# A change to a kernel

A Trainium2 kernel in raw Bass. Each change is traced through the code before it is run; then its result is given, and at the end why.

## The inputs

From the reference program:

~~~python
kernel_name = 'mk_adaln_attn_ffn_d2_seqx_r8_2a09cc'
~~~

The reference program's inputs, by name, type and shape:

~~~text
x: float32 [32, 32, 256]
itok_B_1_198: int32 [32]
itok_B_0_7: int32 [32]
cond_1: float32 [32, 1]
itok_Bx257_0_4111: int32 [32, 257]
itok_B_37_3939: int32 [32]
L0_cond_weights: float32 [200, 32, 32]
L0_attn_ln_g: float32 [256]
L0_attn_ln_b: float32 [256]
L0_attn_Wq: float32 [256, 256]
L0_attn_bq: float32 [256]
L0_attn_Wk: float32 [256, 256]
L0_attn_bk: float32 [256]
L0_attn_Wv: float32 [256, 256]
L0_attn_bv: float32 [256]
L0_attn_Wo: float32 [256, 256]
L0_attn_bo: float32 [256]
L0_cond2_Wg: float32 [256, 1024]
L0_cond2_Wu: float32 [256, 1024]
L0_cond2_Wd: float32 [1024, 256]
L0_cond2_Ag: float32 [8, 256, 16]
L0_cond2_Bg: float32 [8, 16, 1024]
L0_cond2_Au: float32 [8, 256, 16]
L0_cond2_Bu: float32 [8, 16, 1024]
L0_cond2_Ad: float32 [8, 1024, 16]
L0_cond2_Bd: float32 [8, 16, 256]
L0_ffn_w_gate: float32 [1024, 256]
L0_ffn_w_up: float32 [1024, 256]
L0_ffn_w_down: float32 [256, 1024]
L1_cond_Wq: float32 [256, 256]
L1_cond_Wk: float32 [256, 256]
L1_cond_Wv: float32 [256, 256]
L1_cond_Wo: float32 [256, 256]
L1_attn_Wq: float32 [256, 256]
L1_attn_Wk: float32 [256, 256]
L1_attn_Wv: float32 [256, 256]
L1_attn_Wo: float32 [256, 256]
L1_attn_bank_weights: float32 [16, 4]
L1_attn_memories: float32 [4, 16, 16, 16]
L1_attn_memory_norms: float32 [4, 16, 16]
L1_cond2_Wq: float32 [256, 256]
L1_cond2_Wk: float32 [128, 256]
L1_cond2_Wv: float32 [128, 256]
L1_cond2_Wo: float32 [256, 256]
L1_cond2_q_norm_scale: float32 [32]
L1_cond2_k_norm_scale: float32 [32]
L1_cond2_k_blocks: float32 [4112, 4, 16, 32]
L1_cond2_v_blocks: float32 [4112, 4, 16, 32]
L1_ffn_Wr: float32 [16, 256]
L1_ffn_bias: float32 [16]
L1_ffn_Wg: float32 [16, 256, 128]
L1_ffn_Wu: float32 [16, 256, 128]
L1_ffn_Wd: float32 [16, 128, 256]
L1_ffn_sWg: float32 [256, 128]
L1_ffn_sWu: float32 [256, 128]
L1_ffn_sWd: float32 [128, 256]
~~~

## The kernel

This version passes the check below. Parts that the changes do not touch are left out, as marked.

~~~python
from contextlib import ExitStack
import numpy as np
import concourse.bass as bass
from concourse import mybir
F32 = mybir.dt.float32
I32 = mybir.dt.int32
U32 = mybir.dt.uint32
ALU = mybir.AluOpType
ACT = mybir.ActivationFunctionType
AXX = mybir.AxisListType.X
P = 128
B, S, D = 32, 32, 256
T = B * S
KC = D // P
NT = T // P
HALF = T // 2
NH, HD = 16, 16
HID = 1024
NAD, RANK = 8, 16
NBANK = 4
NE = 16
GRP, PHD = 4, 32
BLK, WIN, NSLOT = 16, 128, 257
NKEY = WIN + S
NU = (NKEY + BLK - 1) // BLK + 1
KVROWS = 16 * NSLOT * BLK
NGT = B + B * S // P
NWR = 3
NEG = -1.0e30
BIG = float(2 ** 17)
STEP = float(2 ** 100)
PI = float(np.pi)
def constants():
    p = np.arange(P)
    c = {}
    c["ident"] = np.eye(P, dtype=np.float32)
    m = np.where(np.arange(S)[None, :] > (p % S)[:, None], NEG, 0.0).astype(np.float32)
    c["causal"] = np.tile(m, (1, NH))
    c["parity"] = ((p[:, None] // HD) % 2 == np.arange(2)[None, :]).astype(np.float32)
    c["adapter"] = (p[:, None] // RANK).astype(np.float32)
    c["quad"] = (p[:, None] // 32 == np.arange(4)[None, :]).astype(np.float32)
    j = np.arange(NKEY)[None, :]
    t = (p % S)[:, None]
    c["band"] = np.where((j >= t) & (j <= t + WIN - 1), 0.0, NEG).astype(np.float32)
    c["jstep"] = np.broadcast_to(j.astype(np.float32) * np.float32(STEP), (P, NKEY))
    c["tok"] = t.astype(np.float32)
    half = PHD // 2
    inv = np.float32(1.0) / np.float32(10000.0) ** (np.arange(half, dtype=np.float32) / np.float32(half))
    c["inv"] = np.broadcast_to(inv.astype(np.float32)[None, :], (P, half))
    c["ones"] = np.ones((P, P), np.float32)
    c["e16"] = np.broadcast_to(np.arange(NE, dtype=np.float32)[None, :], (P, NE))
    sel = np.zeros((P, NBANK, KC, P), np.float32)
    for n in range(NBANK):
        for h in range(NH):
            cc, r = divmod(h * HD, P)
            sel[n * NH + h, n, cc, r:r + HD] = 1.0
    c["slots"] = np.broadcast_to(np.arange(NSLOT, dtype=np.float32)[None, :], (P, NSLOT))
    c["jnum"] = np.broadcast_to(j.astype(np.float32), (P, NKEY))
    c["unum"] = np.broadcast_to(np.arange(NU, dtype=np.float32)[None, :], (P, NU))
    c["seqeq"] = (p[:, None] == np.arange(B)[None, :]).astype(np.float32)
    c["seqmod"] = (p[:, None] % 4 == np.arange(4)[None, :]).astype(np.float32)
    c["seqdiv"] = (p[:, None] // 4 == np.arange(B // 4)[None, :]).astype(np.float32)
    c["seq32"] = (p[:, None] * 32).astype(np.float32)
    c["wslot"] = np.broadcast_to((16.0 * np.arange(7, 10)).astype(np.float32)[None, :], (P, 3))
    c["chan"] = t.astype(np.float32)
    c["sel"] = sel.reshape(P, NBANK * KC * P)
    return c
def chunks(w):
    k = w.shape[0] // P
    return w.reshape(k, P, -1).transpose(1, 0, 2).reshape(P, -1)
def rows(v):
    return np.broadcast_to(v.reshape(1, -1), (P, v.size))
def layout(i):
    f = {}
    x = i["x"]
    f["x_tok"] = chunks(x.reshape(T, D))
    f["x_feat"] = chunks(x.reshape(T, D).T)
    f["mix_table"] = i["L0_cond_weights"].reshape(-1, 32)
    small = dict(constants())
    small["ln_g"], small["ln_b"] = chunks(i["L0_attn_ln_g"][:, None]), chunks(i["L0_attn_ln_b"][:, None])
    for n in ("bq", "bk", "bo"):
        small[n] = chunks(i["L0_attn_" + n][:, None])
    small["bv"] = rows(i["L0_attn_bv"])
    small["temp"] = np.repeat(i["cond_1"].reshape(B // 4, 4), 32, axis=1).T
    small["qscale"], small["kscale"] = rows(i["L1_cond2_q_norm_scale"]), rows(i["L1_cond2_k_norm_scale"])
    small["rbias"] = rows(i["L1_ffn_bias"])
    bw = i["L1_attn_bank_weights"]
    z = np.zeros((P, NBANK), np.float32)
    z[:64] = np.tile(bw, (NBANK, 1))
    small["bw_all"] = z
    z = np.zeros((P, 1), np.float32)
    z[:64, 0] = bw.T.reshape(-1)
    small["bw_own"] = z
    nrm = i["L1_attn_memory_norms"]
    z = np.zeros((P, NH * HD), np.float32)
    z[:64] = np.repeat(nrm.reshape(NBANK, -1), NH, axis=0)
    small["norm_all"] = z
    at, cols = {}, []
    n = 0
    for k, v in small.items():
        at[k] = (n, n + v.shape[1])
        n += v.shape[1]
        cols.append(v)
    f["small"] = np.concatenate(cols, axis=1)
    ints = [np.repeat(i["itok_B_1_198"].reshape(B // 4, 4), 32, axis=1).T,
            np.repeat(i["itok_B_37_3939"].reshape(B // 4, 4), 32, axis=1).T,
            rows(i["itok_B_0_7"])]
    pad = np.zeros((P, 1 + B + NSLOT), i["itok_B_37_3939"].dtype)
    pad[:B, 0] = i["itok_B_37_3939"]
    pad[:, 1:1 + B] = rows(i["itok_B_37_3939"])
    pad[:B, 1 + B:] = i["itok_Bx257_0_4111"]
    f["ints"] = np.concatenate(ints + [pad], axis=1)
    f["wA"] = np.concatenate([chunks(i["L0_attn_" + n]) for n in ("Wq", "Wk", "Wv", "Wo")], axis=1)
    f["wB"] = np.concatenate([chunks(i["L1_cond_" + n].T) for n in ("Wq", "Wk", "Wv", "Wo")], axis=1)
    ad = i["L0_cond2_Ag"], i["L0_cond2_Au"], i["L0_cond2_Ad"]
    ag, au, adn = [chunks(a.transpose(1, 0, 2).reshape(a.shape[1], -1)) for a in ad]
    bg, bu, bd = [i["L0_cond2_" + n].reshape(NAD * RANK, -1) for n in ("Bg", "Bu", "Bd")]
    f["wF"] = np.concatenate([ag, au, chunks(i["L0_cond2_Wg"]), chunks(i["L0_cond2_Wu"]), bg, bu,
                              chunks(i["L0_cond2_Wd"]), adn, bd], axis=1)
    f["wG"] = np.concatenate([chunks(i["L0_ffn_w_gate"].T), chunks(i["L0_ffn_w_up"].T),
                              chunks(i["L0_ffn_w_down"].T)], axis=1)
    mem = i["L1_attn_memories"]
    bdm = np.zeros((P, NBANK, KC, P), np.float32)
    nrc = np.zeros((P, KC, NBANK * NH), np.float32)
    for h in range(NH):
        c, r = divmod(h * HD, P)
        bdm[r:r + HD, :, c, r:r + HD] = mem[:, h].transpose(1, 0, 2)
        nrc[r:r + HD, c, h::NH] = nrm[:, h].T
    f["wL"] = np.concatenate([chunks(i["L1_attn_Wq"].T), chunks(i["L1_attn_Wo"].T),
                              bdm.reshape(P, -1), nrc.reshape(P, -1)], axis=1)
    wq = i["L1_cond2_Wq"].reshape(GRP, 2, PHD, D).transpose(1, 0, 2, 3).reshape(D, D)
    wo = i["L1_cond2_Wo"].reshape(D, GRP, 2, PHD).transpose(0, 2, 1, 3).reshape(D, D)
    proj = np.concatenate([wq, i["L1_cond2_Wk"], i["L1_cond2_Wv"]], axis=0).T
    f["wP"] = np.concatenate([chunks(proj), chunks(wo.T)], axis=1)
    kv = [i["L1_cond2_" + n].transpose(0, 2, 1, 3).reshape(KVROWS, GRP * PHD) for n in ("k_blocks", "v_blocks")]
    f["cache"] = np.concatenate(kv, axis=1)
    gate = np.concatenate([i["L1_ffn_Wg"].transpose(1, 0, 2).reshape(D, -1), i["L1_ffn_sWg"]], axis=1)
    up = np.concatenate([i["L1_ffn_Wu"].transpose(1, 0, 2).reshape(D, -1), i["L1_ffn_sWu"]], axis=1)
    down = np.concatenate([i["L1_ffn_Wd"].reshape(-1, D), i["L1_ffn_sWd"]], axis=0)
    f["wR"] = chunks(i["L1_ffn_Wr"].T)
    f["wE"] = np.concatenate([chunks(gate), chunks(up), chunks(down)], axis=1)
    return f, at
def program(nc, small_at, x_tok_d, x_feat_d, mix_table, small_d, ints_d, wA_d, wB_d, wF_d, wG_d, wL_d, wP_d,
            cache, wR_d, wE_d, out):
    new_kv = nc.dram_tensor("new_kv", [T, 2 * P], F32).ap()
    route_d = nc.dram_tensor("route", [NE, T], F32).ap()
    with ExitStack() as ctx:
        sems = {}
        def sem(name):
            if name not in sems:
                sems[name] = ctx.enter_context(nc.semaphore(name))
            return sems[name]
        def sb(name, cols, dt=F32):
            return ctx.enter_context(nc.sbuf_tensor(name, [P, cols], dt))
        small = sb("small", small_d.shape[1])
        ints = sb("ints", ints_d.shape[1], I32)
        xT = sb("xT", KC * T)[:, :].rearrange("p (c t) -> p c t", c=KC)
        wbig = sb("wbig", wF_d.shape[1] + wG_d.shape[1])
        wmid = sb("wmid", wA_d.shape[1] + wB_d.shape[1] + wL_d.shape[1])
        wpage = wbig[:, wE_d.shape[1]:wE_d.shape[1] + wP_d.shape[1]]
        wrt = sb("wrt", wR_d.shape[1])
        work = sb("work", 21504)
        prep = sb("prep", 2048)
        prepi = sb("prepi", 640, I32)
        ps = ctx.enter_context(nc.psum_tensor("ps", [P, 8, 512], F32))
        def const(name):
            a, b = small_at[name]
            return small[:, a:b]
        def cut(t, at, n):
            return t[:, at:at + n]
        ident = const("ident")
        xnT = cut(work, 0, 2048).rearrange("p (c t) -> p c t", c=KC)
        attT = xnT
        yT = cut(work, 2048, 2048).rearrange("p (c t) -> p c t", c=KC)
        kpar = cut(work, 4096, 4096).rearrange("p (c a t) -> p c a t", c=KC, a=2)
        qT = cut(work, 8192, 2048).rearrange("p (c t) -> p c t", c=KC)
        scor = cut(work, 10240, 1536).rearrange("p (r x) -> p r x", r=3)
        prob = cut(work, 11776, 1536).rearrange("p (r x) -> p r x", r=3)
        vpar = cut(work, 13312, 4096).rearrange("p (g a h d) -> p g a h d", g=NT, a=2, h=8)
        pdiag = cut(work, 17408, 4096).rearrange("p (r h q) -> p r h q", r=2, h=NH)
        x_tok = cut(work, 4096, 2048).rearrange("p (g f) -> p g f", g=NT)
        xn_tok = cut(work, 6144, 2048).rearrange("p (g f) -> p g f", g=NT)
        mix_w = cut(work, 8192, 256).rearrange("p (g f) -> p g f", g=NT)
        at = [0]
        def small_buf(n):
            at[0] += n
            return cut(prep, at[0] - n, n)
        stats = small_buf(NT * 6).rearrange("p (g s) -> p g s", g=NT)
        meanvar = small_buf(NT * 2).rearrange("p (g s) -> p g s", g=NT)
        rstd = small_buf(NT)
        ati = [0]
        def int_buf(n):
            ati[0] += n
            return cut(prepi, ati[0] - n, n)
        mix_rows = int_buf(NT)
        admask = small_buf(B)
        temps = small_buf(NT)
        amax = small_buf(NT * NH).rearrange("p (g h) -> p g h", g=NT)
        asum = small_buf(NT * NH).rearrange("p (g h) -> p g h", g=NT)
        arec = small_buf(NT * NH).rearrange("p (g h) -> p g h", g=NT)
        cosb = small_buf(NT * 16).rearrange("p (g f) -> p g f", g=NT)
        sinb = small_buf(NT * 16).rearrange("p (g f) -> p g f", g=NT)
        key_row = small_buf(NGT)
        key_rowi = int_buf(NGT)
        new_row = small_buf(NGT)
        new_rowi = int_buf(NGT)
        thr = small_buf(B)
        coef = small_buf(1)
        rms = small_buf(NT * 12)
        ang = small_buf(NT * 16)
        angk = small_buf(NT * 16)
        angc = small_buf(NT * 16)
        tokpos = small_buf(NT)
        gated = cut(work, 4096, 1024).rearrange("p (r x) -> p r x", r=2)
        hid = cut(work, 5120, 1536).rearrange("p (r x) -> p r x", r=3)
        zlow = cut(work, 6656, 2048).rearrange("p (m t) -> p m t", m=2)
        zdown = cut(work, 8704, 512)
        rawact = cut(work, 6656, 1024).rearrange("p (r x) -> p r x", r=2)
        share = cut(work, 7680, 2048).rearrange("p (r x) -> p r x", r=4)
        class Attention:
            def __init__(self, tag, inp, w_at, in_ready, load, biased, out_to):
                self.tag, self.inp, self.in_ready, self.load, self.biased, self.out_to = (
                    tag, inp, in_ready, load, biased, out_to)
                w = cut(wmid, w_at, 2048).rearrange("p (m c o) -> p m c o", m=4, c=KC)
                self.wq, self.wk, self.wv, self.wo = [w[:, m] for m in range(4)]
            def s(self, name):
                return sem(self.tag + "_" + name)
            def tensor(self, pe):
                s, inp = self.s, self.inp
                pe.wait_ge(sem(self.load), 16)
                pe.wait_ge(sem(self.in_ready[0]), self.in_ready[1])
                for c in range(KC):
                    for n in range(2):
                        for k in range(KC):
                            mm = nc.tensor.matmul(ps[:, 2 * c + n, :], self.wk[:, k, c * P:(c + 1) * P],
                                                  inp[:, k, n * HALF:(n + 1) * HALF], start=(k == 0), stop=(k == KC - 1))
                        mm.then_inc(s("k_done"), 1)
                for c in range(KC):
                    for n in range(2):
                        for k in range(KC):
                            mm = nc.tensor.matmul(ps[:, 4 + 2 * c + n, :], self.wq[:, k, c * P:(c + 1) * P],
                                                  inp[:, k, n * HALF:(n + 1) * HALF], start=(k == 0), stop=(k == KC - 1))
                        mm.then_inc(s("q_done"), 1)
                for g in range(NT):
                    if g % 2 == 0:
                        pe.wait_ge(s("k_kept"), 2 * (g // 2) + 2)
                    for k in range(KC):
                        mm = nc.tensor.matmul(ps[:, g // 2, (g % 2) * D:(g % 2 + 1) * D], inp[:, k, g * P:(g + 1) * P],
                                              self.wv[:, k, :], start=(k == 0), stop=(k == KC - 1))
                    if g % 2:
                        mm.then_inc(s("v_done"), 1)
                for hf in range(2):
                    pe.wait_ge(s("q_kept"), 4)
                    pe.wait_ge(s("k_kept"), 8)
                    if hf:
                        pe.wait_ge(s("v_kept"), 8)
                    for g4 in range(4):
                        for c in range(KC):
                            for pr in range(4):
                                for j in range(4):
                                    t0 = (4 * (4 * hf + g4) + j) * S
                                    mm = nc.tensor.matmul(
                                        ps[32 * j:32 * j + 32, 4 * (1 - hf) + pr, (2 * g4 + c) * 64:(2 * g4 + c + 1) * 64],
                                        qT[32 * pr:32 * pr + 32, c, t0:t0 + S], kpar[32 * pr:32 * pr + 32, c, :, t0:t0 + S],
                                        start=True, stop=True)
                    mm.then_inc(s("scores_done"), 1)
                for g in range(NT):
                    pe.wait_ge(s("p_ready"), 4 * (g + 1))
                    if g == 0:
                        pe.wait_ge(s("scaled"), 4)
                        pe.wait_ge(s("v_kept"), 8)
                    if g >= 4:
                        pe.wait_ge(s("o_kept"), g - 3)
                    for c in range(KC):
                        for pr in range(4):
                            for a in range(2):
                                mm = nc.tensor.matmul(ps[32 * pr:32 * pr + 32, 4 + g % 4, c * P:(c + 1) * P],
                                                      vpar[:, g, a, 4 * c + pr, :], pdiag[:, g % 2, 4 * pr + 2 * c + a, :],
                                                      start=(a == 0), stop=(a == 1))
                    mm.then_inc(s("pv_done"), 1)
                pe.wait_ge(s("o_kept"), NT)
                for c in range(KC):
                    for n in range(2):
                        for k in range(KC):
                            mm = nc.tensor.matmul(ps[:, 2 * c + n, :], self.wo[:, k, c * P:(c + 1) * P],
                                                  attT[:, k, n * HALF:(n + 1) * HALF], start=(k == 0), stop=(k == KC - 1))
                        mm.then_inc(s("proj_done"), 1)
            def vector(self, dve):
                s = self.s
                for c in range(KC):
                    for n in range(2):
                        dve.wait_ge(s("k_done"), 2 * c + n + 1)
                        for a in range(2):
                            o = kpar[:, c, a, n * HALF:(n + 1) * HALF]
                            par = const("parity")[:, a:a + 1]
                            if self.biased:
                                nc.vector.tensor_scalar(o, ps[:, 2 * c + n, :], const("bk")[:, c:c + 1], par,
                                                        ALU.add, ALU.mult).then_inc(s("k_kept"), 1)
                            else:
                                nc.vector.tensor_scalar(o, ps[:, 2 * c + n, :], par, None, ALU.mult).then_inc(s("k_kept"), 1)
                dve.wait_ge(sem("zeroed"), 2)
                for i in range(4):
                    dve.wait_ge(s("v_done"), i + 1)
                    v = ps[:, i, :].rearrange("p (g h a d) -> p g h a d", g=2, h=8, a=2)
                    bv = const("bv").rearrange("p (h a d) -> p h a d", h=8, a=2)
                    for a in range(2):
                        if self.biased:
                            for g in range(2):
                                ins = nc.vector.tensor_tensor(vpar[:, 2 * i + g, a, :, a * HD:(a + 1) * HD],
                                                              v[:, g, :, a, :], bv[:, :, a, :], ALU.add)
                            ins.then_inc(s("v_kept"), 1)
                        else:
                            nc.vector.tensor_copy(vpar[:, 2 * i:2 * i + 2, a, :, a * HD:(a + 1) * HD],
                                                  v[:, :, :, a, :]).then_inc(s("v_kept"), 1)
                def up_to_exponent(g):
                    hf, g4, r = g // 4, g % 4, g % 3
                    dve.wait_ge(s("scores_done"), hf + 1)
                    if g >= 3:
                        dve.wait_ge(s("exp_done"), g - 2)
                    scale = 0.25 if self.biased else temps[:, g:g + 1]
                    o = scor[:, r, :].rearrange("p (b x) -> p b x", b=4)
                    nc.vector.scalar_tensor_tensor(o, ps[:, 4 * (1 - hf):4 * (1 - hf) + 4, g4 * P:(g4 + 1) * P], scale,
                                                   const("causal").rearrange("p (b x) -> p b x", b=4),
                                                   ALU.mult, ALU.add).then_inc(s("scaled"), 1)
                    dve.wait_ge(s("scaled"), g + 1)
                    sc = scor[:, r, :].rearrange("p (h k) -> p h k", h=NH)
                    nc.vector.tensor_reduce(amax[:, g, :], sc, AXX, ALU.max).then_inc(s("max_done"), 1)
                    dve.wait_ge(s("max_done"), g + 1)
                    nc.vector.tensor_tensor(sc, sc, amax[:, g, :].unsqueeze(2).to_broadcast([P, NH, S]),
                                            ALU.subtract).then_inc(s("shifted"), 1)
                def from_exponent(g):
                    r = g % 3
                    dve.wait_ge(s("exp_done"), g + 1)
                    pr = prob[:, r, :].rearrange("p (h k) -> p h k", h=NH)
                    nc.vector.tensor_reduce(asum[:, g, :], pr, AXX, ALU.add).then_inc(s("sum_done"), 1)
                    dve.wait_ge(s("sum_done"), g + 1)
                    nc.vector.reciprocal(arec[:, g, :], asum[:, g, :]).then_inc(s("rec_done"), 1)
                    dve.wait_ge(s("rec_done"), g + 1)
                    nc.vector.tensor_tensor(pr, pr, arec[:, g, :].unsqueeze(2).to_broadcast([P, NH, S]),
                                            ALU.mult).then_inc(s("normed"), 1)
                    dve.wait_ge(s("normed"), g + 1)
                    if g >= 2:
                        dve.wait_ge(s("pv_done"), g - 1)
                    for j in range(4):
                        q = slice(32 * j, 32 * j + 32)
                        nc.vector.transpose(pdiag[q, g % 2, :, q], pr[q]).then_inc(s("p_ready"), 1)
                for g in range(NT + 1):
                    if g < NT:
                        up_to_exponent(g)
                    if g >= 1:
                        from_exponent(g - 1)
                for c in range(KC):
                    for n in range(2):
                        dve.wait_ge(s("proj_done"), 2 * c + n + 1)
                        to = self.out_to[:, c, n * HALF:(n + 1) * HALF]
                        if self.biased:
# ... lines 357 to 370 left out
                def keep_output(g):
                    act.wait_ge(s("pv_done"), g + 1)
                    nc.scalar.activation(attT[:, :, g * P:(g + 1) * P],
                                         ps[:, 4 + g % 4, 0:D].rearrange("p (c t) -> p c t", c=KC),
                                         ACT.Copy).then_inc(s("o_kept"), 1)
# ... lines 376 to 385 left out
            def __init__(self, tag, inp, gate, up, down, nj, in_ready, load, lora=None, routed=0, add=True,
                         out_to=None, extra_tensor=None, extra_vector=None, extra_scalar=None):
                self.tag, self.inp, self.gate, self.up, self.down, self.nj = tag, inp, gate, up, down, nj
                self.in_ready, self.load, self.lora, self.routed = in_ready, load, lora, routed
                self.add, self.out_to = add, out_to
                self.extra_tensor, self.extra_vector, self.extra_scalar = extra_tensor, extra_vector, extra_scalar
                self.units = [(n, j) for n in range(2) for j in range(nj)]
            def s(self, name):
                return sem(self.tag + "_" + name)
            def acc(self, n, oc):
                return ps[:, oc if self.lora else 2 * n + oc, :]
# ... lines 397 to 485 left out
            def scalar(self, act):
                s = self.s
                for i, (n, j) in enumerate(self.units):
                    act.wait_ge(s("gate_done"), i + 1)
                    if i >= 2:
                        act.wait_ge(s("h_ready"), i - 1)
                    dst = rawact[:, i % 2, :] if self.routed else gated[:, i % 2, :]
                    nc.scalar.activation(dst, ps[:, 4 + 2 * (i % 2), :], ACT.Silu).then_inc(
                        s("raw_ready" if self.routed else "act_ready"), 1)
                    if self.extra_scalar:
                        self.extra_scalar(act, i)
# ... lines 497 to 510 left out
        def tmp(n, rows=B):
            tmp_at[0] += n
            return work[0:rows, tmp_at[0] - n:tmp_at[0]]
# ... lines 514 to 529 left out
        def row(name, n=None):
            c = const(name)[0:B, :]
            return c if n is None else c[:, 0:n]
# ... lines 533 to 569 left out
            def from_tensor():
                dve.wait_ge(sem("prep_spread"), 1)
                return nc.vector.tensor_copy(key_row, ps[:, 3, 0:NGT])
# ... lines 573 to 612 left out
        N_PREP = sum(1 for _ in prep_steps(None))
        N_SPREAD = 8 + NU + 9 + 9 + 4
        PREP_A = 5
# ... lines 616 to 618 left out
            def run(n):
                for _ in range(n):
                    step = next(steps, None)
                    if step is None:
                        return
                    if done[0] == 0:
                        dve.wait_ge(sem("ld_ints"), 16)
                    else:
                        dve.wait_ge(sem("prep_step"), done[0])
                    step().then_inc(sem("prep_step"), 1)
                    done[0] += 1
# ... lines 630 to 641 left out
        LIN = [(c, n) for c in range(KC) for n in range(2)]
        MEM = [(m, n, c) for m in range(NBANK) for n in range(2) for c in range(KC)]
# ... lines 644 to 657 left out
            def memories(u):
                m, n, c = MEM[u]
                pe.wait_ge(sem("lin_scaled"), u + 1)
                nc.tensor.matmul(ps[:, 2 * c + n, :], bdm[:, m, c, :], sigq[:, u % 4, :],
                                 start=(m == 0), stop=(m == NBANK - 1)).then_inc(sem("lin_mem"), 1)
# ... lines 663 to 690 left out
            def sigma(u):
                c, n = LIN[u]
                dve.wait_ge(sem("lin_exp"), u + 1)
                nc.vector.scalar_tensor_tensor(sig[:, c, n * HALF:(n + 1) * HALF], ps[:, 4 + u, :], 0.0,
                                               expo[:, u % 2, :], ALU.max, ALU.add).then_inc(sem("lin_sig"), 1)
# ... lines 696 to 773 left out
            def keys(q4):
                pe.wait_ge(sem(f"overlay{q4}"), 16 * 5)
                if q4:
                    pe.wait_ge(sem("page_kT"), 2 * q4)
                for j in range(4):
                    nc.tensor.transpose(ps[:, 0, j * P:(j + 1) * P], kv[:, 4 * q4 + j, 0:P], ident)
                nc.tensor.transpose(ps[:, 1, 0:P], kv[:, B + q4, 0:P], ident).then_inc(sem("page_k"), 1)
            def scores(b):
                pe.wait_ge(sem("page_kT"), 2 * (b // 4) + 2)
                if b >= 2:
                    pe.wait_ge(sem("page_scaled"), b - 1)
                for a in range(2):
                    mm = nc.tensor.matmul(ps[:, 2 + b % 2, a * NKEY:(a + 1) * NKEY],
                                          qmask[:, b, 2 * a:2 * a + 2, :, :].rearrange("p g h t -> p (g h t)"),
                                          kT[:, b % 4, :], start=True, stop=True)
                mm.then_inc(sem("page_scores"), 1)
            def turn(b):
                pe.wait_ge(sem("page_norm"), 2 * (b + 1))
                if b >= 2:
                    pe.wait_ge(sem("page_pT"), b - 1)
                for a in range(2):
                    tr = nc.tensor.transpose(ps[:, 4 + b % 2, a * P:(a + 1) * P], pex[:, b % 2, a, 0:P], ident)
                tr.then_inc(sem("page_turned"), 1)
            def turn_last(q4):
                if q4:
                    pe.wait_ge(sem("page_lT"), 4 * q4)
                for a in range(2):
                    tr = nc.tensor.transpose(ps[:, 6, a * P:(a + 1) * P],
                                             plast[:, a, :, :].rearrange("p b j -> p (b j)"), ident)
                tr.then_inc(sem("page_lturned"), 1)
# ... lines 804 to 878 left out
            def before(b):
                stt(pmk[:, b % 2, :], const("jstep"), thr[:, b:b + 1], const("band"), ALU.subtract, ALU.min)\
                    .then_inc(sem("page_mask"), 1)
                dve.wait_ge(sem("page_mask"), b + 1)
                dve.wait_ge(sem("page_scores"), b + 1)
                stt(psc[:, b % 2], ps[:, 2 + b % 2, 0:2 * NKEY].rearrange("p (a j) -> p a j", a=2), 1.0 / 16,
                    pmk[:, b % 2:b % 2 + 1, :].to_broadcast([P, 2, NKEY]), ALU.mult, ALU.add).then_inc(sem("page_scaled"), 1)
                dve.wait_ge(sem("page_scaled"), b + 1)
                nc.vector.tensor_reduce(pst[:, b, 0:2], psc[:, b % 2], AXX, ALU.max, negate=True)\
                    .then_inc(sem("page_max"), 1)
            def after(b):
                dve.wait_ge(sem("page_exp"), 2 * b + 2)
                nc.vector.reciprocal(pst[:, b, 4:6], pst[:, b, 2:4]).then_inc(sem("page_rec"), 1)
                dve.wait_ge(sem("page_rec"), b + 1)
                r = pst[:, b, 4:6].unsqueeze(2)
                if b % 4 == 0 and b:
                    dve.wait_ge(sem("page_lturned"), b // 4)
                x = pex[:, b % 2]
                tt(plast[:, :, b % 4, :], x[:, :, P:NKEY], r.to_broadcast([P, 2, S]), ALU.mult).then_inc(sem("page_norm"), 1)
                tt(x[:, :, 0:P], x[:, :, 0:P], r.to_broadcast([P, 2, P]), ALU.mult).then_inc(sem("page_norm"), 1)
            def keep(b):
                dve.wait_ge(sem("page_turned"), b + 1)
                if b % 4 == 0 and b:
                    dve.wait_ge(sem("page_pv"), b // 4)
                nc.vector.tensor_copy(pT[:, b % 4], ps[:, 4 + b % 2, 0:2 * P].rearrange("p (a q) -> p a q", a=2))\
                    .then_inc(sem("page_pT"), 1)
# ... lines 905 to 930 left out
            def keep_last(q4):
                act.wait_ge(sem("page_lturned"), q4 + 1)
                if q4:
                    act.wait_ge(sem("page_pv"), q4)
                for j in range(4):
                    nc.scalar.activation(plastT[:, :, j, :], ps[:, 6, 0:2 * P].rearrange("p (a q) -> p a q", a=2),
                                         ACT.Copy, scale=const("quad")[:, j:j + 1]).then_inc(sem("page_lT"), 1)
            def keep_output(q4):
                act.wait_ge(sem("page_pv"), q4 + 1)
                nc.scalar.activation(oT[:, :, q4 * P:(q4 + 1) * P].rearrange("p h (b t) -> p b h t", b=4),
                                     ps[:, 7, 0:256].rearrange("p (b h t) -> p b h t", b=4, h=2),
                                     ACT.Copy).then_inc(sem("page_o"), 1)
            for b in range(B):
                if b % 4 == 0:
                    act.wait_ge(sem("page_k"), b // 4 + 1)
                    if b:
                        act.wait_ge(sem("page_scores"), b)
                    nc.scalar.activation(kT[:, :, 0:P], ps[:, 0, :].rearrange("p (b j) -> p b j", b=4), ACT.Copy)\
                        .then_inc(sem("page_kT"), 1)
                    nc.scalar.activation(kT[:, :, P:NKEY], ps[:, 1, 0:P].rearrange("p (b j) -> p b j", b=4), ACT.Copy)\
                        .then_inc(sem("page_kT"), 1)
                act.wait_ge(sem("page_max"), b + 1)
                if b >= 2:
                    act.wait_ge(sem("page_turned"), b - 1)
                    act.wait_ge(sem("page_norm"), 2 * b - 2)
                for a in range(2):
                    nc.scalar.activation(pex[:, b % 2, a, :], psc[:, b % 2, a, :], ACT.Exp, bias=pst[:, b, a:a + 1],
                                         accum_out=pst[:, b, 2 + a:3 + a]).then_inc(sem("page_exp"), 1)
                if b % 4 == 0 and b:
                    keep_last(b // 4 - 1)
                if b % 4 == 2 and b > 2:
                    keep_output(b // 4 - 1)
            keep_last(B // 4 - 1)
            keep_output(B // 4 - 1)
        wr = wrt[:, :].rearrange("p (c e) -> p c e", c=KC)
        routew = work[0:NE, 9728:9728 + T]
        r0 = 2048
        logit = cut(work, r0, P).rearrange("p (g e) -> p g e", g=NT)
        prb = cut(work, r0 + 128, P).rearrange("p (g e) -> p g e", g=NT)
        wgt = cut(work, r0 + 256, P).rearrange("p (g e) -> p g e", g=NT)
        oh = cut(work, r0 + 384, P).rearrange("p (g e) -> p g e", g=NT)
        best = cut(work, r0 + 512, 64).rearrange("p (g x) -> p g x", g=NT)
        bidx = cut(work, r0 + 576, 64).rearrange("p (g x) -> p g x", g=NT)
        rst = cut(work, r0 + 640, 64).rearrange("p (g x) -> p g x", g=NT)
        bidxu = int_buf(64).rearrange("p (g x) -> p g x", g=NT)
        def route_tensor_first(pe):
            pe.wait_ge(sem("ld_wR"), 16)
            pe.wait_ge(sem("page_out"), 4)
            for g in range(NT):
                for k in range(KC):
                    mm = nc.tensor.matmul(ps[:, 2, g * NE:(g + 1) * NE], cT[:, k, g * P:(g + 1) * P], wr[:, k, :],
                                          start=(k == 0), stop=(k == KC - 1))
            mm.then_inc(sem("route_logit"), 1)
        def route_tensor(pe, i):
            if i != 1:
                return
            pe.wait_ge(sem("route_w"), 1)
            for g in range(NT):
                tr = nc.tensor.transpose(ps[0:NE, 2 + g // 4, (g % 4) * P:(g % 4 + 1) * P], wgt[:, g, :], ident)
                if g % 4 == 3:
                    tr.then_inc(sem("route_turned"), 1)
        def route_vector(dve):
            tt = nc.vector.tensor_tensor
            bc = lambda a: a.unsqueeze(2).to_broadcast([P, NT, NE])
            step = [0]
            def link(ins):
                ins.then_inc(sem("route_step"), 1)
                step[0] += 1
                dve.wait_ge(sem("route_step"), step[0])
            dve.wait_ge(sem("route_logit"), 1)
            link(tt(logit, ps[:, 2, 0:P].rearrange("p (g e) -> p g e", g=NT),
                    const("rbias").unsqueeze(1).to_broadcast([P, NT, NE]), ALU.add))
            link(nc.vector.tensor_reduce(rst[:, :, 0], logit, AXX, ALU.max))
            tt(logit, logit, bc(rst[:, :, 0]), ALU.subtract).then_inc(sem("route_shift"), 1)
            dve.wait_ge(sem("route_exp"), 1)
            link(nc.vector.tensor_reduce(rst[:, :, 1], prb, AXX, ALU.add))
            link(nc.vector.reciprocal(rst[:, :, 2], rst[:, :, 1]))
            link(tt(prb, prb, bc(rst[:, :, 2]), ALU.mult))
            for g in range(NT):
                link(nc.vector.max(best[:, g, :], prb[:, g, :]))
                link(nc.vector.max_index(bidxu[:, g, :].bitcast(U32), best[:, g, :], prb[:, g, :]))
            link(nc.vector.tensor_copy(bidx, bidxu))
            e3 = const("e16").unsqueeze(1).to_broadcast([P, NT, NE])
            link(tt(oh, e3, bc(bidx[:, :, 0]), ALU.is_equal))
            link(tt(wgt, e3, bc(bidx[:, :, 1]), ALU.is_equal))
            link(tt(wgt, wgt, oh, ALU.add))
            link(tt(wgt, wgt, prb, ALU.mult))
            link(nc.vector.scalar_tensor_tensor(rst[:, :, 3], best[:, :, 0], 1e-9, best[:, :, 1], ALU.add, ALU.add))
            link(nc.vector.reciprocal(rst[:, :, 4], rst[:, :, 3]))
            tt(wgt, wgt, bc(rst[:, :, 4]), ALU.mult).then_inc(sem("route_w"), 1)
            for n in range(2):
                dve.wait_ge(sem("route_turned"), n + 1)
                nc.vector.tensor_copy(routew[:, n * HALF:(n + 1) * HALF], ps[0:NE, 2 + n, :]).then_inc(sem("route_kept"), 1)
        def route_scalar(act):
            act.wait_ge(sem("route_shift"), 1)
            nc.scalar.activation(prb, logit, ACT.Exp).then_inc(sem("route_exp"), 1)
        att_a = Attention("attA", xnT, 0, ("mix_out", 4), "ld_wA", True, xT)
        att_b = Attention("attB", xT, 2048, ("ffnB_out", 4), "ld_wB", False, yT)
        def weights(base, *shapes):
            got = []
            for k, n in shapes:
                got.append(cut(wbig, base, k * n).rearrange("p (k n) -> p k n", k=k))
                base += k * n
            return got
        ag, au, wgA, wuA, bg, bu, wdA, adn, bd = weights(
            0, (KC, P), (KC, P), (KC, HID), (KC, HID), (1, HID), (1, HID), (HID // P, D), (HID // P, P), (1, D))
        wgB, wuB, wdB = weights(wF_d.shape[1], (KC, HID), (KC, HID), (HID // P, D))
        moe_cols = (NE + 1) * P
        wgE, wuE, wdE = weights(0, (KC, moe_cols), (KC, moe_cols), (NE + 1, D))
        lora = {"first": [ag, au], "second": [bg[:, 0, :], bu[:, 0, :]], "down_first": adn, "down_second": bd[:, 0, :]}
        state = {}
        def prep_vector(per_unit):
            def run(dve, i):
                if "prep" not in state:
                    state["prep"] = prep_run(dve)
                state["prep"](per_unit)
            return run
        def prep_tensor(pe, i):
            if i != -(-N_SPREAD // PREP_A) + 1:
                return
            pe.wait_ge(sem("prep_step"), N_SPREAD)
            nc.tensor.transpose(ps[:, 3, 0:B], krow[:, 0:P], ident[0:B, 0:B])
            nc.tensor.matmul(ps[:, 3, B:NGT], last32.rearrange("p q j -> p (q j)"), row("seqdiv"), start=True, stop=True)
            nc.tensor.matmul(ps[:, 3, 64:64 + 3 * B * NWR], row("ones"), spread.rearrange("p k b s -> p (k b s)"),
                             start=True, stop=True).then_inc(sem("prep_spread"), 1)
        def angles_scalar(act, i):
            if i != 15:
                return
            act.wait_ge(sem("prep_step"), N_PREP)
            nc.scalar.activation(sinb.rearrange("p g f -> p (g f)"), ang[:, :], ACT.Sin).then_inc(sem("rope_ready"), 1)
            nc.scalar.activation(cosb.rearrange("p g f -> p (g f)"), angc[:, :], ACT.Sin).then_inc(sem("rope_ready"), 1)
        ffn_a = Gated("ffnA", xT, wgA, wuA, wdA, HID // P, ("attA_out", 4), "ld_wF", lora=lora, add=False, out_to=yT,
                      extra_tensor=prep_tensor, extra_vector=prep_vector(PREP_A))
        ffn_b = Gated("ffnB", yT, wgB, wuB, wdB, HID // P, ("ffnA_out", 4), "ld_wG", add=True, out_to=xT,
                      extra_vector=prep_vector(6), extra_scalar=angles_scalar)
        moe = Gated("moe", cT, wgE, wuE, wdE, NE + 1, ("page_out", 4), "ld_wE", routed=NE, add=True, out_to=xT,
                    extra_tensor=route_tensor)
        block = ctx.enter_context(nc.Block())
        @block.sync
        def _(sp):
            for name, dst, src in (("ld_ints", ints, ints_d), ("ld_small", small, small_d)):
                sp.dma_start(dst[:, :], src).then_inc(sem(name), 16)
            sp.dma_start(x_tok.rearrange("p g f -> p (g f)"), x_tok_d).then_inc(sem("ld_x_tok"), 16)
            sp.dma_start(wmid[:, 0:2048], wA_d).then_inc(sem("ld_wA"), 16)
            sp.dma_start(xT.rearrange("p c t -> p (c t)"), x_feat_d).then_inc(sem("ld_x_feat"), 16)
            n = wF_d.shape[1]
            sp.dma_start(wbig[:, 0:n], wF_d).then_inc(sem("ld_wF"), 16)
            sp.dma_start(wbig[:, n:n + wG_d.shape[1]], wG_d).then_inc(sem("ld_wG"), 16)
            sp.dma_start(wmid[:, 2048:4096], wB_d).then_inc(sem("ld_wB"), 16)
            sp.dma_start(wmid[:, 4096:4096 + wL_d.shape[1]], wL_d).then_inc(sem("ld_wL"), 16)
            sp.dma_start(wrt[:, :], wR_d).then_inc(sem("ld_wR"), 16)
            sp.wait_ge(sem("ffnB_out"), 4)
            sp.dma_start(wpage, wP_d).then_inc(sem("ld_wP"), 16)
            sp.dma_start(wbig[:, 0:wE_d.shape[1]], wE_d).then_inc(sem("ld_wE"), 16)
            for g in range(NT):
                sp.wait_ge(sem("page_rot"), 4 * g + 4)
                sp.wait_ge(sem("page_raw"), 3 * g + 3)
                sp.dma_start(new_kv[g * P:(g + 1) * P, :], newkv[:, g, :]).then_inc(sem("page_new"), 16)
            sp.wait_ge(sem("route_kept"), 2)
            sp.dma_start(route_d[:, :], routew[:, :]).then_inc(sem("route_stored"), 16)
            sp.wait_ge(sem("route_stored"), 16)
            for n in range(2):
                for e in range(NE):
                    r = n * NE + e
                    if r >= 4:
                        old = r - 4
                        sp.wait_ge(sem("moe_act_ready"), (old // NE) * (NE + 1) + old % NE + 1)
                    sp.dma_start(share[:, r % 4, :], route_d[e:e + 1, n * HALF:(n + 1) * HALF].to_broadcast([P, HALF]))\
                        .then_inc(sem(f"share{r % 4}"), 16)
            for n in range(2):
                sp.wait_ge(sem("moe_out"), 2 * n + 2)
                sp.dma_start(out.rearrange("(c p) t -> p c t", p=P)[:, :, n * HALF:(n + 1) * HALF],
                             xT[:, :, n * HALF:(n + 1) * HALF]).then_inc(sem("stored"), 16)
            sp.wait_ge(sem("stored"), 32)
        @block.gpsimd
        def _(pool):
            def gather(dst, table, rows, bound=None):
                return nc.gpsimd.indirect_dma_start(
                    dst, None, table, bass.IndirectOffsetOnAxis(ap=rows.bitcast(U32), axis=0),
                    **({} if bound is None else {"bounds_check": bound, "oob_is_err": False}))
            pool.wait_ge(sem("mix_rows"), 1)
            for g in range(NT):
                gather(mix_w[:, g, :], mix_table, mix_rows[:, g:g + 1]).then_inc(sem("mix_gather"), 16)
            nc.gpsimd.memset(vpar.rearrange("p g a h d -> p (g a h d)"), 0.0).then_inc(sem("zeroed"), 1)
            nc.gpsimd.memset(pdiag.rearrange("p r h q -> p (r h q)"), 0.0).then_inc(sem("zeroed"), 1)
            pool.wait_ge(sem("attB_out"), 4)
            pool.wait_ge(sem("prep_step"), N_PREP)
            order = [t for q4 in range(B // 4) for t in [B + q4] + list(range(4 * q4, 4 * q4 + 4))]
            for t in order:
                gather(kv[:, t, :], cache, key_rowi[:, t:t + 1]).then_inc(sem("cached"), 16)
            pool.wait_ge(sem("cached"), 16 * NGT)
            pool.wait_ge(sem("page_new"), 16 * NT)
            for n, t in enumerate(order):
                gather(kv[:, t, :], new_kv, new_rowi[:, t:t + 1], T - 1).then_inc(sem(f"overlay{n // 5}"), 16)
            moe.gpsimd(pool)
        @block.scalar
        def _(act):
            act.wait_ge(sem("mix_var"), 1)
            nc.scalar.activation(rstd[:, :], rstd[:, :], ACT.Sqrt).then_inc(sem("mix_sqrt"), 1)
            att_a.scalar(act)
            ffn_a.scalar(act)
            ffn_b.scalar(act)
            att_b.scalar(act)
            lin_scalar(act)
            page_scalar(act)
            route_scalar(act)
            moe.scalar(act)
        @block.vector
        def _(dve):
            dve.wait_ge(sem("ld_ints"), 16)
            dve.wait_ge(sem("ld_small"), 16)
            nc.vector.tensor_scalar(mix_rows, ints[:, 0:NT], 32.0, const("chan"), ALU.mult, ALU.add)\
                .then_inc(sem("mix_rows"), 1)
            nc.vector.tensor_scalar(admask[:, :], ints[:, 2 * NT:2 * NT + B], const("adapter"), None, ALU.is_equal)\
                .then_inc(sem("masks"), 1)
            nc.vector.tensor_scalar(temps[:, :], const("temp"), 4.0, 0.25, ALU.min, ALU.mult).then_inc(sem("masks"), 1)
            for g in range(NT):
                dve.wait_ge(sem("mixed"), (g | 1) + 1)
                m = ps[:, g // 2, (g % 2) * D:(g % 2 + 1) * D]
                nc.vector.bn_stats(stats[:, g, :], m).then_inc(sem("mix_stats"), 1)
                dve.wait_ge(sem("mix_stats"), g + 1)
                nc.vector.bn_aggr(meanvar[:, g, :], stats[:, g, :]).then_inc(sem("mix_aggr"), 1)
            dve.wait_ge(sem("mix_aggr"), NT)
            nc.vector.tensor_scalar(rstd[:, :], meanvar[:, :, 1], 1e-5, None, ALU.add).then_inc(sem("mix_var"), 1)
            dve.wait_ge(sem("mix_sqrt"), 1)
            nc.vector.reciprocal(rstd[:, :], rstd[:, :]).then_inc(sem("mix_rstd"), 1)
            dve.wait_ge(sem("mix_rstd"), 1)
            for g in range(NT):
                nc.vector.tensor_scalar(xn_tok[:, g, :], ps[:, g // 2, (g % 2) * D:(g % 2 + 1) * D],
                                        meanvar[:, g, 0:1], rstd[:, g:g + 1], ALU.subtract, ALU.mult)\
                    .then_inc(sem("mix_norm"), 1)
            for c in range(KC):
                for h in range(2):
                    dve.wait_ge(sem("mix_turned"), 2 * c + h + 1)
                    nc.vector.tensor_scalar(xnT[:, c, h * HALF:(h + 1) * HALF], ps[:, 4 + 2 * c + h, :],
                                            const("ln_g")[:, c:c + 1], const("ln_b")[:, c:c + 1], ALU.mult, ALU.add)\
                        .then_inc(sem("mix_out"), 1)
            att_a.vector(dve)
            dve.wait_ge(sem("masks"), 2)
            ffn_a.vector(dve)
            ffn_b.vector(dve)
            att_b.vector(dve)
            lin_vector(dve)
            page_vector(dve)
            route_vector(dve)
            moe.vector(dve)
        @block.tensor
        def _(pe):
            pe.wait_ge(sem("ld_x_tok"), 16)
            pe.wait_ge(sem("mix_gather"), 16 * NT)
            for g in range(NT):
                for j in range(4):
                    q = slice(32 * j, 32 * j + 32)
                    mm = nc.tensor.matmul(ps[q, g // 2, (g % 2) * D:(g % 2 + 1) * D], mix_w[q, g, :], x_tok[q, g, :],
                                          start=True, stop=True)
                mm.then_inc(sem("mixed"), 1)
            pe.wait_ge(sem("ld_small"), 16)
            for c in range(KC):
                for g in range(NT):
                    pe.wait_ge(sem("mix_norm"), g + 1)
                    tr = nc.tensor.transpose(ps[:, 4 + 2 * c + g // 4, (g % 4) * P:(g % 4 + 1) * P],
                                             xn_tok[:, g, c * P:(c + 1) * P], ident)
                    if g % 4 == 3:
                        tr.then_inc(sem("mix_turned"), 1)
            att_a.tensor(pe)
            ffn_a.tensor(pe)
            ffn_b.tensor(pe)
            att_b.tensor(pe)
            lin_tensor(pe)
            page_tensor(pe)
            route_tensor_first(pe)
            moe.tensor(pe)
def kernel(**inputs):
    import concourse.bacc as _bacc
    from concourse.bass_utils import run_bass_kernel_spmd as _run
    nc = _bacc.Bacc("TRN2", target_bir_lowering=False, num_devices=1)
    arrays, args = {}, []
    packed, small_at = layout({k: np.asarray(v) for k, v in inputs.items()})
    for name in ("x_tok", "x_feat", "mix_table", "small", "ints", "wA", "wB", "wF", "wG", "wL", "wP", "cache", "wR", "wE"):
        a = np.ascontiguousarray(packed[name])
        arrays[f"in_{name}_dram"] = a
        args.append(nc.dram_tensor(f"in_{name}_dram", a.shape, mybir.dt.from_np(a.dtype), kind="ExternalInput").ap())
    args.append(nc.dram_tensor("out_0_dram", (D, T), F32, kind="ExternalOutput").ap())
    program(nc, small_at, *args)
    r = _run(nc, [arrays], core_ids=[0])
    return r.results[0]["out_0_dram"].T.reshape(B, S, D)
~~~

## The check

Each version is built for the chip and then run in the instruction-level simulator with its race detector on. The run must end, and the outputs must be finite and agree with the reference within bounds. A version can fail by a data race, a semaphore race, a deadlock, NaN or inf, wrong values, a read of memory that it has not written, or a refusal by the build. The simulator fills memory that was never written with NaN and refuses most reads of bytes that still belong to an earlier tile. The race detector takes semaphore waits and drains, with what follows from them, as order. Queue order serves between TensorE's matmuls and transposes, except in the row-tile case below; on another engine it does not order a compute instruction's write after an earlier compute instruction's read, whatever the distance. It also counts as data races, when nothing orders them, two engines on one PSUM bank and 32-partition quadrant, reads included; two matmuls from different row tiles of one tiling mode into one bank and quadrant; and two Pool instructions in which different Q7 cores both read or both write the same 16 partitions, the cores being counted from each operand's start partition. A wait on an engine's compute instruction covers its earlier compute instructions. Most reads of SBUF or PSUM bytes last written under another tensor's name are refused, padding included.

## Change 1, to the kernel above

~~~diff
--- before.py
+++ after.py
@@ -141,7 +141,7 @@
     f["wE"] = np.concatenate([chunks(gate), chunks(up), chunks(down)], axis=1)
     return f, at
 def program(nc, small_at, x_tok_d, x_feat_d, mix_table, small_d, ints_d, wA_d, wB_d, wF_d, wG_d, wL_d, wP_d,
-            cache, wR_d, wE_d, out):
+            cache, wR_d, wE_d, out, dbg, dbg2):
     new_kv = nc.dram_tensor("new_kv", [T, 2 * P], F32).ap()
     route_d = nc.dram_tensor("route", [NE, T], F32).ap()
     with ExitStack() as ctx:
@@ -183,6 +183,7 @@
         mix_w = cut(work, 8192, 256).rearrange("p (g f) -> p g f", g=NT)
         at = [0]
         def small_buf(n):
+            print("SB",at[0],n)
             at[0] += n
             return cut(prep, at[0] - n, n)
         stats = small_buf(NT * 6).rearrange("p (g s) -> p g s", g=NT)
@@ -1101,7 +1102,10 @@
                 sp.wait_ge(sem("moe_out"), 2 * n + 2)
                 sp.dma_start(out.rearrange("(c p) t -> p c t", p=P)[:, :, n * HALF:(n + 1) * HALF],
                              xT[:, :, n * HALF:(n + 1) * HALF]).then_inc(sem("stored"), 16)
-            sp.wait_ge(sem("stored"), 32)
+            sp.dma_start(dbg[:, 0:2048], prep[:, :]).then_inc(sem("stored"), 16)
+            sp.dma_start(dbg[:, 2048:2048 + 10240], work[:, 11264:21504]).then_inc(sem("stored"), 16)
+            sp.dma_start(dbg2, new_kv[:, :]).then_inc(sem("stored"), 16)
+            sp.wait_ge(sem("stored"), 80)
         @block.gpsimd
         def _(pool):
             def gather(dst, table, rows, bound=None):
@@ -1211,6 +1215,8 @@
         arrays[f"in_{name}_dram"] = a
         args.append(nc.dram_tensor(f"in_{name}_dram", a.shape, mybir.dt.from_np(a.dtype), kind="ExternalInput").ap())
     args.append(nc.dram_tensor("out_0_dram", (D, T), F32, kind="ExternalOutput").ap())
+    args.append(nc.dram_tensor("dbg", (128, 12288), F32, kind="ExternalOutput").ap())
+    args.append(nc.dram_tensor("dbg2", (1024, 256), F32, kind="ExternalOutput").ap())
     program(nc, small_at, *args)
     r = _run(nc, [arrays], core_ids=[0])
     return r.results[0]["out_0_dram"].T.reshape(B, S, D)
~~~

### Trace

1. The diff, hunk by hunk.
   - `program` gains two parameters, `dbg` and `dbg2`.
   - `small_buf` prints its offset and size while the kernel is traced.
   - SP gains three DMAs after the two output stores: `prep[:, :]` to `dbg[:, 0:2048]`, `work[:, 11264:21504]` to `dbg[:, 2048:12288]`, and `new_kv` to `dbg2`. Each raises `stored` by 16, and the last wait goes from 32 to 80.
   - `kernel` declares `dbg` (128, 12288) and `dbg2` (1024, 256) as F32 external outputs, appended after `out_0_dram`.

2. Arguments. The call passes fourteen inputs, then `out`, `dbg`, `dbg2`, and the new signature ends `out, dbg, dbg2`. The order matches. The returned value is still `r.results[0]["out_0_dram"]`. The `print` emits no instruction.

3. Shapes.
   - `prep` is [128, 2048] and its target is 2048 columns wide.
   - 21504 - 11264 = 10240, and 2048 + 10240 = 12288, so the second target ends exactly at the edge of `dbg`.
   - `new_kv` is [1024, 256], the same as `dbg2`.
   - All are plain F32 copies from SBUF or DRAM to DRAM on SP, with no cast and no PSUM. For a 128-partition row copy there are far fewer than 65,535 descriptors per engine.

4. Semaphore `stored`. The two output stores give 32 and the three dumps 48, in all 80. The single wait is `sp.wait_ge(sem("stored"), 80)`, which only the full sum of all five DMAs meets. Partial increments from several DMAs mix, but no wait sits at a lower value. This wait can end and is not ambiguous.

5. Do the dumps race with earlier writers? Before them SP passes `sp.wait_ge(sem("moe_out"), 2 * n + 2)` for n = 1, value 4, at the end of the MoE phase. Who increments `moe_out` is left out.
   - For `new_kv`: the eight stores raise `page_new`, Pool waits `16 * NT` = 128, then issues the overlays, PE waits `overlay{q4}` at 80, and page results lead to `page_out` and the MoE. The stores are ordered before the dump by that chain.
   - For `prep` and `work`, the visible writers belong to phases ahead of the MoE. The MoE's visible buffers, among them `gated` 4096-5120, `rawact` 6656-7680, `share` 7680-9728 and `routew` 9728-10752, are all below 11264. No printed write to the dumped ranges follows the MoE.

6. Is `work[:, 11264:21504]` written throughout? `scor` covers 10240-11776; three slots r = g % 3 are each written over 512 columns by `scalar_tensor_tensor`. `prob` covers 11776-13312, and `from_exponent` reads all of it after the exponent. The memsets fill `vpar` 13312-17408 and `pdiag` 17408-21504. Every column is therefore written under the name `work`, on 128 partitions. This closes without needing the left-out page code.

7. Is `prep[:, 0:2048]` written throughout? The printed `small_buf` calls are added in order:
   - `stats` 48, `meanvar` 16, `rstd` 8: 72.
   - `admask` 32, `temps` 8: 112.
   - `amax`, `asum`, `arec`, 128 each: 496.
   - `cosb`, `sinb`, 128 each: 752.
   - `key_row` 40, `new_row` 40: 832.
   - `thr` 32, `coef` 1: 865.
   - `rms` 96: 961.
   - `ang`, `angk`, `angc`, 128 each: 1345.
   - `tokpos` 8: 1353.
   Columns 1353 to 2047, 695 of them, belong to no printed buffer. Does anything fill `prep` whole? The printed Pool memsets target only `vpar` and `pdiag`; the loads target `small`, `ints`, `x_tok`, `wmid`, `xT`, `wbig` and `wrt`. Left-out lines could call `small_buf` again; `logit`, `prb`, `rst` and the `tmp` rows are cut from `work`. `prepi` is likewise sized with slack: the printed `int_buf` calls take 8 + 40 + 40 + 64 = 152 of 640.

8. What the tail read does. The original program addresses `prep` only through `small_buf` in the printed lines, so the slack was never touched. `sp.dma_start(dbg[:, 0:2048], prep[:, :])` is the first access to it. It reads columns on 128 partitions that hold the simulator's NaN fill, and would copy them into an external output. No schedule alters that.

9. Weighing. The range of `work`, the DRAM dump, the shapes and the count of 80 hold on the printed lines. The one fault is the read of the unallocated tail of `prep`; it would be met as an unwritten read, or otherwise as NaN in `dbg`. The forecast is a failure by reading memory that was never written, with some room left for unseen allocations or an unchecked debug output.

Verdict before the run: it reads memory that it has not written, or goes out of bounds (chance of passing: 14 in 100).

### Result

The version read memory that it had not written, or went out of bounds.

~~~text
RuntimeError: Attempt to read data for sbuf tensor prep (id: 13) accessed memory that's partially uninitialized
~~~

## Trying a fix

Steps 7 and 8 found it: the message's sbuf tensor prep (id: 13), "partially uninitialized", matches the dump of `prep[:, :]`, slack included. Filling that slack on VectorE keeps the full-width dump and leaves unwritten-read checking intact for the allocated buffers.

~~~diff
--- before.py
+++ after.py
@@ -1142,4 +1142,5 @@
         @block.vector
         def _(dve):
+            nc.vector.memset(prep[:, at[0]:2048], 0.0)
             dve.wait_ge(sem("ld_ints"), 16)
             dve.wait_ge(sem("ld_small"), 16)
~~~

`at[0]` is final when the vector block is traced, so the memset starts behind every allocation and overlaps none. SP waits on `route_kept`, raised by later VectorE copies, which orders the memset before the dump. The remaining risk is an allocated buffer such as `coef` or `rms` that left-out lines write only in part, or a late writer that the dumps do not wait for. A pass is likely. Chance of passing: 77 in 100.

The patched version read memory that it had not written, or went out of bounds.

~~~text
RuntimeError: Attempt to read data for sbuf tensor prep (id: 13) accessed memory that's partially uninitialized
~~~

### A second try, on top of the first

The run shows that the first patch fell short: the same message names prep (id: 13), though columns from `at[0]` up are now filled. The dump `prep[:, :]` reads 2048 columns on 128 partitions, so unwritten bytes must remain below `at[0]`. The printed lines fill `stats`, `meanvar`, `rstd`, `admask` and `temps` on all partitions, so the gap is likely in a buffer with left-out writers, such as `coef` or `rms`. This repair gives every byte of `prep` a value before any real writer; one memset of the whole tensor does so without guessing the buffer. VectorE's later writes need a wait behind it. A semaphore of its own was refused by the build, `pop from an empty set`, so `mix_rows` serves both: the memset raises it to 1, the row computation to 2, and Pool waits for 2.

~~~diff
--- before.py
+++ after.py
@@ -1113,5 +1113,5 @@
                     dst, None, table, bass.IndirectOffsetOnAxis(ap=rows.bitcast(U32), axis=0),
                     **({} if bound is None else {"bounds_check": bound, "oob_is_err": False}))
-            pool.wait_ge(sem("mix_rows"), 1)
+            pool.wait_ge(sem("mix_rows"), 2)
             for g in range(NT):
                 gather(mix_w[:, g, :], mix_table, mix_rows[:, g:g + 1]).then_inc(sem("mix_gather"), 16)
@@ -1142,5 +1142,6 @@
         @block.vector
         def _(dve):
-            nc.vector.memset(prep[:, at[0]:2048], 0.0)
+            nc.vector.memset(prep[:, :], 0.0).then_inc(sem("mix_rows"), 1)
+            dve.wait_ge(sem("mix_rows"), 1)
             dve.wait_ge(sem("ld_ints"), 16)
             dve.wait_ge(sem("ld_small"), 16)
~~~

Every byte of `prep` is written first, and no semaphore is added. VectorE's second increment of `mix_rows` is ordered after its own wait for 1, and Pool's wait for 2 needs both, so neither count is ambiguous. ScalarE's write to `rstd` follows `mix_var`. The remaining risks are a left-out wait on `mix_rows`, a left-out late writer racing with a dump, or unwritten bytes elsewhere; step 6 closed `work`. A pass is likely. Chance of passing: 84 in 100.

The patched version passed the check.

The pass confirms that the dump's read of `prep` was the refusal; it was not run on a chip. The patch cures the read by giving all of `prep` a value, at the cost of no longer catching a kernel buffer that lacks a write. Naming `coef` or `rms` was a guess at left-out lines. The wait on `mix_rows` was not tested alone. Narrowing the dump to written buffers is another place to mend.

## Why change 1 failed

The check refuses most reads of memory that was never written, and applies this to every byte that the dump copies from `prep`, whether or not the kernel uses that byte. Before the change no printed line read the tensor whole: reads went through the buffers cut from it.

The bytes are of two kinds. The columns past the last buffer have no printed writer; no run filled the buffers and left those columns alone, so this half rests on the printed lines. The first try filled everything from `at[0]` up and met the same refusal, so bytes inside the allocated part were unwritten as well. The message does not say which, and the printed lines do not settle it. A dump of the whole scratch tensor needs a writer for each byte of each buffer, on all 128 partitions, as well as for the slack.

On a chip (not run) the unwritten bytes would put leftover contents into `dbg`, while `kernel` returns `out_0_dram`, which the dump does not touch. The objection is to the unwritten read, by the stated rule of the check.

The trace in hindsight. The forecast named the right kind of failure. Steps 7 and 8 led to it, and their recount holds: 1353 of 2048 on the printed calls, 695 left. Step 9 was too narrow in calling the tail the one fault: the first try filled it and the refusal stayed, so some byte below `at[0]` was unwritten too. Step 7 counted allocated columns, which is not the same as written ones. It rested in part on left-out lines, and step 6 took the write of `prob` from an exponent that is not printed. The pass of the patched version settles in the simulator that the `work` and `new_kv` dumps and the wait at 80 are accepted.

To carry over. When a debug dump copies a whole scratch tensor, add up what is cut from it and check that every column copied has a writer on every partition; slack, or a part of a buffer, that the kernel never reads becomes a fault as soon as the dump reads it.
